# Double-buffered raw weight loads and an earlier ternary schedule in the `prepare` phase

A Trainium2 kernel in raw Bass, reviewed for correctness before it was run.

## The reference

~~~python
import numpy as np
import jax
import jax.numpy as jnp
def _softmax(x, axis=-1):
    return jax.nn.softmax(x, axis=axis)
def _gelu(x):
    return jax.nn.gelu(x, approximate=True)
def _silu(x):
    return jax.nn.silu(x)
def _sigmoid(x):
    return jax.nn.sigmoid(x)
def _layernorm(x, axis=-1, eps=1e-05):
    m = jnp.mean(x, axis=axis, keepdims=True)
    v = jnp.var(x, axis=axis, keepdims=True)
    return (x - m) / jnp.sqrt(v + eps)
def _scatter_add(tgt, idx, src, axis=0):
    return tgt.at[idx].add(src)
def _segment_sum(src, seg, n):
    return jax.ops.segment_sum(src, seg, n)
kernel_name = 'mk_seq_postln_d1_jaxref_r4_eefe30'
def setup_inputs(seed: int=0):
    np.random.seed(seed)
    _w = jnp.asarray
    def _L0_attn_setup():
        import jax, jax.numpy as jnp
        import numpy as np
        D_MODEL = 512
        NUM_HEADS = 16
        HEAD_DIM = D_MODEL // NUM_HEADS
        LAYER_IDX = 0
        NUM_LAYERS = 13
        REINIT_LAMBDA = 0.8
        def _heads(t, B, S):
            return t.reshape(B, S, NUM_HEADS, HEAD_DIM).transpose(0, 2, 1, 3)
        key = jax.random.key(seed)
        ks = jax.random.split(key, 8)
        B, S = (2, 512)
        x = jax.random.normal(ks[0], (B, S, D_MODEL), dtype=jnp.float32)
        init = 1.0 / np.sqrt(D_MODEL)
        def w(k):
            return jax.random.uniform(k, (D_MODEL, D_MODEL), dtype=jnp.float32, minval=-init, maxval=init)
        lam_init = REINIT_LAMBDA * ((LAYER_IDX + 1) / NUM_LAYERS)
        return {'x': x, 'q1_w': w(ks[1]), 'k1_w': w(ks[2]), 'q2_w': w(ks[3]), 'k2_w': w(ks[4]), 'v_w': w(ks[5]), 'o_w': w(ks[6]), 'lambda_param': jnp.full((NUM_HEADS,), lam_init, dtype=jnp.float32)}
    _L0_attn_in = _L0_attn_setup()
    def _L0_ffn_setup():
        import jax, jax.numpy as jnp
        import numpy as np
        D_MODEL = 512
        HIDDEN = int(2 * D_MODEL * 4 / 3)
        def ternary_quant(w):
            s = jnp.mean(jnp.abs(w))
            q = jnp.clip(jnp.round(w / s), -1.0, 1.0) * s
            return w + jax.lax.stop_gradient(q - w)
        key = jax.random.key(seed)
        k0, k1, k2, k3 = jax.random.split(key, 4)
        x = jax.random.normal(k0, (4, 1024, D_MODEL), dtype=jnp.float32)
        std_in = 1.0 / np.sqrt(D_MODEL)
        std_h = 1.0 / np.sqrt(HIDDEN)
        w1 = jax.random.uniform(k1, (HIDDEN, D_MODEL), jnp.float32, -std_in, std_in)
        w3 = jax.random.uniform(k2, (HIDDEN, D_MODEL), jnp.float32, -std_in, std_in)
        w2 = jax.random.uniform(k3, (D_MODEL, HIDDEN), jnp.float32, -std_h, std_h)
        return {'x': x, 'w1': w1, 'w3': w3, 'w2': w2}
    _L0_ffn_in = _L0_ffn_setup()
    _d = {'L0_attn_x': _L0_attn_in['x'], 'L0_attn_q1_w': _L0_attn_in['q1_w'], 'L0_attn_k1_w': _L0_attn_in['k1_w'], 'L0_attn_q2_w': _L0_attn_in['q2_w'], 'L0_attn_k2_w': _L0_attn_in['k2_w'], 'L0_attn_v_w': _L0_attn_in['v_w'], 'L0_attn_o_w': _L0_attn_in['o_w'], 'L0_attn_lambda_param': _L0_attn_in['lambda_param'], 'L0_ffn_w1': _L0_ffn_in['w1'], 'L0_ffn_w3': _L0_ffn_in['w3'], 'L0_ffn_w2': _L0_ffn_in['w2']}
    _x0 = _d['L0_attn_x']
    _d['L0_attn_x'] = jax.random.normal(jax.random.fold_in(jax.random.key(seed), 1), (2, 1024, 512), dtype=_x0.dtype)
    del _x0
    return _d
def reference(L0_attn_x, L0_attn_q1_w, L0_attn_k1_w, L0_attn_q2_w, L0_attn_k2_w, L0_attn_v_w, L0_attn_o_w, L0_attn_lambda_param, L0_ffn_w1, L0_ffn_w3, L0_ffn_w2):
    def _L0_attn_ref(x, q1_w, k1_w, q2_w, k2_w, v_w, o_w, lambda_param):
        import jax, jax.numpy as jnp
        import numpy as np
        D_MODEL = 512
        NUM_HEADS = 16
        HEAD_DIM = D_MODEL // NUM_HEADS
        LAYER_IDX = 0
        NUM_LAYERS = 13
        REINIT_LAMBDA = 0.8
        def _heads(t, B, S):
            return t.reshape(B, S, NUM_HEADS, HEAD_DIM).transpose(0, 2, 1, 3)
        B, S, _ = x.shape
        q1 = _heads(x @ q1_w.T, B, S)
        k1 = _heads(x @ k1_w.T, B, S)
        q2 = _heads(x @ q2_w.T, B, S)
        k2 = _heads(x @ k2_w.T, B, S)
        v = _heads(x @ v_w.T, B, S)
        scale = jnp.sqrt(jnp.float32(HEAD_DIM))
        attn1 = jax.nn.softmax(jnp.einsum('bhqd,bhkd->bhqk', q1, k1) / scale, axis=-1)
        attn2 = jax.nn.softmax(jnp.einsum('bhqd,bhkd->bhqk', q2, k2) / scale, axis=-1)
        lam = lambda_param.reshape(1, NUM_HEADS, 1, 1)
        out = jnp.einsum('bhqk,bhkd->bhqd', attn1 - lam * attn2, v)
        out = out.transpose(0, 2, 1, 3).reshape(B, S, D_MODEL)
        return out @ o_w.T
    def _L0_ffn_ref(x, w1, w3, w2):
        import jax, jax.numpy as jnp
        import numpy as np
        D_MODEL = 512
        HIDDEN = int(2 * D_MODEL * 4 / 3)
        def ternary_quant(w):
            s = jnp.mean(jnp.abs(w))
            q = jnp.clip(jnp.round(w / s), -1.0, 1.0) * s
            return w + jax.lax.stop_gradient(q - w)
        w1q = ternary_quant(w1)
        w3q = ternary_quant(w3)
        w2q = ternary_quant(w2)
        h1 = jnp.einsum('bsd,hd->bsh', x, w1q)
        h3 = jnp.einsum('bsd,hd->bsh', x, w3q)
        g = jax.nn.silu(h1) * h3
        return jnp.einsum('bsh,dh->bsd', g, w2q)
    x = L0_attn_x
    x = _layernorm(x + _L0_attn_ref(x, L0_attn_q1_w, L0_attn_k1_w, L0_attn_q2_w, L0_attn_k2_w, L0_attn_v_w, L0_attn_o_w, L0_attn_lambda_param), axis=-1)
    x = _layernorm(x + _L0_ffn_ref(x, L0_ffn_w1, L0_ffn_w3, L0_ffn_w2), axis=-1)
    return x
_drawn_inputs = setup_inputs
def setup_inputs(seed=0):
    import zlib
    import numpy as np
    out = dict(_drawn_inputs(seed))
    spreads = {'L0_attn_lambda_param': (0.0615384615957737, 0.6)}
    factors = {'L0_attn_q1_w': 8.0,
     'L0_attn_k1_w': 7.967,
     'L0_attn_q2_w': 8.0,
     'L0_attn_k2_w': 8.0,
     'L0_attn_v_w': 4.791,
     'L0_attn_o_w': 4.723}
    for name, (base, spread) in spreads.items():
        noise = np.random.default_rng([zlib.crc32(name.encode()), seed]).standard_normal(out[name].shape)
        drawn = base * np.exp(spread * noise) if base else spread * noise
        out[name] = jnp.asarray(drawn.astype(out[name].dtype))
    for name, factor in factors.items():
        out[name] = (out[name] * factor).astype(out[name].dtype)
    return out
~~~

## The kernel before

This version passed the check below.

Parts that the change does not touch are left out, as marked.

~~~python
from contextlib import ExitStack
import concourse.bass as bass
from concourse import mybir
F32 = mybir.dt.float32
F32R = mybir.dt.float32r
F16 = mybir.dt.float16
ALU = mybir.AluOpType
ACT = mybir.ActivationFunctionType
AX = mybir.AxisListType
P = 128
B, S, D = 2, 1024, 512
H, DH = 16, 32
HIDDEN = int(2 * D * 4 / 3)
T = B * S
KC = D // P
FC = -(-HIDDEN // P)
HP = FC * P
LAST = HIDDEN - (FC - 1) * P
G = P // DH
NG = H // G
QB = 512
NQB = S // QB
SC = S // P
QT = QB // P
UNITS = QT * G
NSTEP = B * NQB * NG
NBLK = B * NQB
MATS = 4
NW = MATS + 1
EPS = 1e-5
SCORE_SCALE = float(DH) ** -0.5
XSCALE = 1024.0
GSCALE = 2.0 ** -24
def scopes(nc, ctx, sems=None):
    def sb(name, shape, dt):
        return ctx.enter_context(nc.sbuf_tensor(name, shape, dt))
    def sem(name):
        return (sems or ctx).enter_context(nc.semaphore(name))
    return sb, sem
SIDE = 6
PV_SLOT = {2: 3, 6: 0, 10: 1, 14: 2}
JOB_SLOT = {u: k for k, u in enumerate((3, 4, 5, 7, 8, 9, 11, 12, 13, 15))}
NJOB = len(JOB_SLOT)
JOBS = [("qk", m, tb) for m in range(MATS) for tb in range(S // 512)] + [("v", MATS, tb) for tb in range(S // 512)]
GATES = -(-FC // 2)
GATE_SLOT = {u: k for k, u in enumerate((5, 7, 8, 9, 11, 12))}
F0 = NG
NTILE = NSTEP - F0
class Projections:
    def __init__(self, nc, ctx, sems, xT, w5, qk, vs, psum):
# ... lines 51 to 65 left out
        self.product, self.got_hi, self.got_lo = (sem("p_" + n) for n in ("product", "got_hi", "got_lo"))
        self.stored = [sem(f"p_stored{i}") for i in range(2)]
    def load_x(self, sp, b):
        if b:
# ... lines 70 to 73 left out
    def load_w(self, sp, j, first):
        if not first:
            sp.wait_ge(self.w_lo_ok, NW * j)
        sp.dma_start(self.w_raw[:].rearrange("p m c f -> p (m c f)"),
                     self.w5[bass.ds(j % NG, 1)].rearrange("a p n -> p (a n)")).then_inc(self.w_in, 16)
    def split_x_hi(self, act, b, c):
        act.wait_ge(self.x_in[c], 16 * (b + 1))
# ... lines 81 to 118 left out
    def take_hi(self, act, j, k, bank, first):
        kind, m, tb = JOBS[k]
        act.wait_ge(self.product, NJOB * j + k + 1)
        if not (first and k < 2):
            act.wait_ge(self.stored[k % 2], (NJOB // 2) * 32 * j + k // 2 * 32)
        if kind == "v":
            self.nc.scalar.activation(self.out_v[:, k % 2, 0:256], self.psum[:, bank, 0:256], ACT.Copy).then_inc(self.got_hi, 1)
# ... lines 126 to 137 left out
    def store(self, sp, j, b, k):
# ... lines 139 to 142 left out
        if kind == "qk":
            for part, stage in ((1, self.out_lo), (0, self.out_hi)):
                sp.dma_start(self.qk[b, m, part, bass.ds(f, P), tb * 512:(tb + 1) * 512],
                             stage[:, k % 2, :].bitcast(F32)).then_inc(self.stored[k % 2], 16)
        else:
            for c in (1, 0):
                sp.dma_start(self.vs[b, tb * 512 + c * 256:tb * 512 + (c + 1) * 256, bass.ds(f, P)].rearrange("(q p) f -> p q f", p=P),
                             self.out_v[:, k % 2, c * 256:(c + 1) * 256].rearrange("p (q f) -> p q f", q=2)).then_inc(self.stored[k % 2], 16)
class FeedForward:
    def __init__(self, nc, ctx, sems, x, oT, wq, wod, facs, ident, out, psum):
# ... lines 153 to 205 left out
        self.down = sem("f_down")
        self.stored = sem("f_stored")
    def load_weights(self, sp):
        for dst, src, done in ((self.wo_hi[:].rearrange("p c d -> p (c d)").bitcast(F32), self.wod[0], self.wo_in),
# ... lines 210 to 214 left out
    def load(self, sp, t):
        sp.dma_start(self.o_raw[:], self.oT[:, bass.ds(t * P, P)].rearrange("(c p) t -> p c t", p=P)).then_inc(self.x_in, 16)
        sp.dma_start(self.res[:], self.x[bass.ds(t * P, P), :]).then_inc(self.x_in, 16)
    def split_hi(self, act, t):
        act.wait_ge(self.x_in, 32 * t + 32)
        self.nc.scalar.activation(self.o_hi[:].rearrange("p c t -> p (c t)"), self.o_raw[:].rearrange("p c t -> p (c t)"),
                                  ACT.Copy).then_inc(self.o_hi_ok, 1)
    def split_lo(self, pool, t):
        pool.wait_ge(self.o_hi_ok, t + 1)
        self.nc.gpsimd.tensor_tensor(self.o_lo[:], self.o_raw[:], self.o_hi[:].bitcast(F32), ALU.subtract).then_inc(self.o_lo_ok, 1)
    def project(self, pe, t, bank, half):
        if half == 0:
            pe.wait_ge(self.o_lo_ok, t + 1)
        products = [(op, wp, c) for op, wp in ((self.o_hi, self.wo_hi), (self.o_hi, self.wo_lo), (self.o_lo, self.wo_hi))
                    for c in range(KC)]
        for n in range(half * 6, half * 6 + 6):
            op, wp, c = products[n]
            last = self.nc.tensor.matmul(self.psum[:, bank, :], op[:, c, :], wp[:, c, :], start=n == 0, stop=n == 3 * KC - 1)
        if half:
            last.then_inc(self.projected, 1)
    def moments(self, dve, t, ln, step, stat):
        dve.wait_ge(step, 3 * t + 1)
        self.nc.vector.bn_stats(self.stats[:, ln, :], self.z[:, ln, :]).then_inc(step, 1)
        dve.wait_ge(step, 3 * t + 2)
        self.nc.vector.memset(self.pause[:], 0.0)
        self.nc.vector.bn_aggr(self.mv[:, ln, :], self.stats[:, ln, :]).then_inc(step, 1)
        dve.wait_ge(step, 3 * t + 3)
        self.nc.vector.tensor_scalar(self.mv[:, ln, 1:2], self.mv[:, ln, 1:2], EPS, None, ALU.add).then_inc(stat, 1)
    def power(self, pool, t, ln, stat, done):
        pool.wait_ge(stat, t + 1)
        self.nc.gpsimd.tensor_tensor(self.rstd[:, ln:ln + 1], self.mv[:, ln, 1:2], self.expo[:], ALU.pow).then_inc(done, 1)
    def residual(self, dve, t, bank):
        dve.wait_ge(self.projected, t + 1)
        self.nc.vector.tensor_tensor(self.z[:, 0, :], self.psum[:, bank, :], self.res[:], ALU.add).then_inc(self.step1, 1)
        self.moments(dve, t, 0, self.step1, self.stat1)
    def norm1(self, dve, t):
        dve.wait_ge(self.pow1, t + 1)
        self.nc.vector.tensor_scalar(self.y[:], self.z[:, 0, :], self.mv[:, 0, 0:1], self.rstd[:, 0:1], ALU.subtract,
                                     ALU.mult).then_inc(self.y_ok, 1)
    def flip(self, pe, t, bank):
        pe.wait_ge(self.y_ok, t + 1)
        for c in range(KC):
            last = self.nc.tensor.transpose(self.psum[:, bank, c * P:(c + 1) * P], self.y[:, c * P:(c + 1) * P], self.ident[:])
        last.then_inc(self.flipped, 1)
    def y_parts_hi(self, act, t, bank):
        act.wait_ge(self.flipped, t + 1)
        self.nc.scalar.activation(self.y_hi[:].rearrange("p c t -> p (c t)"), self.psum[:, bank, :], ACT.Copy,
                                  scale=XSCALE).then_inc(self.y_hi_ok, 1)
    def y_parts_lo(self, dve, t, bank):
        dve.wait_ge(self.y_hi_ok, t + 1)
        self.nc.vector.scalar_tensor_tensor(self.y_lo[:].rearrange("p c t -> p (c t)"), self.psum[:, bank, :], XSCALE,
                                            self.y_hi[:].rearrange("p c t -> p (c t)"), ALU.mult, ALU.subtract).then_inc(self.y_lo_ok, 1)
    def gate_width(self, q):
        return min(2, FC - 2 * q) * P
    def hidden_pair(self, pe, t, q, bank, m):
        if q == 0 and m == 0:
            pe.wait_ge(self.y_lo_ok, t + 1)
        for f in range(self.gate_width(q) // P):
            n = 0
            for part in (self.y_hi, self.y_lo):
                for c in range(KC):
                    last = self.nc.tensor.matmul(self.psum[:, bank, m * 256 + f * P:m * 256 + (f + 1) * P],
                                                 self.w13[:, m, c, (2 * q + f) * P:(2 * q + f + 1) * P], part[:, c, :],
                                                 start=n == 0, stop=n == 2 * KC - 1)
                    n += 1
        if m:
            last.then_inc(self.hidden, 1)
    def tanh(self, act, t, q, bank):
        w = self.gate_width(q)
        act.wait_ge(self.hidden, GATES * t + q + 1)
        if q >= 2:
            act.wait_ge(self.halved, GATES * t + q - 1)
        self.nc.scalar.activation(self.th[:, q % 2, 0:w], self.psum[:, bank, 0:w], ACT.Tanh, scale=self.facs[:, 0:1]).then_inc(self.tanhed, 1)
    def gate(self, dve, t, q, bank):
        w = self.gate_width(q)
        dve.wait_ge(self.tanhed, GATES * t + q + 1)
        self.nc.vector.scalar_tensor_tensor(self.half_gate[:, 0:w], self.th[:, q % 2, 0:w], 1.0, self.psum[:, bank, 0:w],
                                            ALU.add, ALU.mult).then_inc(self.halved, 1)
    def gate2(self, dve, t, q, bank):
        w = self.gate_width(q)
        if q >= 2:
            dve.wait_ge(self.g_lo_ok, GATES * t + q - 1)
        dve.wait_ge(self.halved, GATES * t + q + 1)
        self.nc.vector.scalar_tensor_tensor(self.gated[:, q % 2, 0:w], self.half_gate[:, 0:w], GSCALE,
                                            self.psum[:, bank, 256:256 + w], ALU.mult, ALU.mult).then_inc(self.gate_ok, 1)
    def gate_hi(self, act, t, q):
        w = self.gate_width(q)
        act.wait_ge(self.gate_ok, GATES * t + q + 1)
        self.nc.scalar.activation(self.g_hi[:, 2 * q:2 * q + w // P, :].rearrange("p c t -> p (c t)"), self.gated[:, q % 2, 0:w],
                                  ACT.Copy).then_inc(self.g_hi_ok, 1)
    def gate_lo(self, pool, t, q):
        w = self.gate_width(q)
        pool.wait_ge(self.g_hi_ok, GATES * t + q + 1)
        self.nc.gpsimd.tensor_tensor(self.g_lo[:, 2 * q:2 * q + w // P, :].rearrange("p c t -> p (c t)"), self.gated[:, q % 2, 0:w],
                                     self.g_hi[:, 2 * q:2 * q + w // P, :].rearrange("p c t -> p (c t)"), ALU.subtract).then_inc(self.g_lo_ok, 1)
    def back(self, pe, t, bank, piece):
        chunks = range(3 * piece, min(FC, 3 * piece + 3))
        pe.wait_ge(self.g_lo_ok, GATES * t + chunks[-1] // 2 + 1)
        for f in chunks:
            for part in (self.g_hi, self.g_lo):
                last = self.nc.tensor.matmul(self.psum[:, bank, :], part[:, f, :], self.w2[:, f, :],
                                             start=f == 0 and part is self.g_hi, stop=f == FC - 1 and part is self.g_lo)
        if piece == 3:
            last.then_inc(self.down, 1)
    def residual2(self, dve, t, bank):
        dve.wait_ge(self.down, t + 1)
        self.nc.vector.scalar_tensor_tensor(self.z[:, 1, :], self.psum[:, bank, :], self.facs[:, 1:2], self.y[:], ALU.mult,
                                            ALU.add).then_inc(self.step2, 1)
        self.moments(dve, t, 1, self.step2, self.stat2)
    def norm2(self, dve, t):
        dve.wait_ge(self.pow2, t + 1)
        self.nc.vector.tensor_scalar(self.fin[:], self.z[:, 1, :], self.mv[:, 1, 0:1], self.rstd[:, 1:2], ALU.subtract,
                                     ALU.mult).then_inc(self.fin_ok, 1)
    def store(self, sp, t):
        sp.wait_ge(self.fin_ok, t + 1)
        sp.dma_start(self.out[bass.ds(t * P, P), :], self.fin[:]).then_inc(self.stored, 16)
def prepare(nc, ctx, proj, wff, woT, wq, wod, facs, ones):
    sb, sem = scopes(nc, ctx)
    N = KC * HP
    raw = sb("q_raw", [P, N], F32)
    below = sb("q_below", [P, N], F16)
    tern = sb("q_tern", [P, N], F16)
    part = sb("q_part", [P, 1], F32)
    half = sb("q_half", [P, 2], F32)
    wo_raw = sb("q_wo_raw", [P, KC * D], F32)
    wo_hi = sb("q_wo_hi", [P, KC * D], F32R)
    wo_lo = sb("q_wo_lo", [P, KC * D], F32R)
    raw_in, summed, reduced, halved, compared, ternary, stored, wo_in, wo_hi_ok, wo_lo_ok, ones_ok, facs_ok = (
        sem("q_" + n) for n in ("raw_in", "summed", "reduced", "halved", "compared", "ternary", "stored", "wo_in",
                                "wo_hi_ok", "wo_lo_ok", "ones_ok", "facs_ok"))
    BANKS = 5
    sum_bank = proj.psum[:, 7, 0:1]
    with nc.Block() as block:
        @block.sync
        def _(sp):
            proj.load_w(sp, 0, True)
            proj.load_x(sp, 0)
            sp.dma_start(wo_raw[:].rearrange("p (c d) -> p c d", c=KC), woT.rearrange("(c p) d -> p c d", p=P)).then_inc(wo_in, 16)
            def stores(j, other=None):
                for k in range(NJOB):
                    if k == 2:
                        proj.load_w(sp, j + 1, False)
                    proj.store(sp, j, 0, k)
                    if other is not None:
                        other(k)
            stores(0)
            sp.wait_ge(wo_lo_ok, 1)
            sp.dma_start(wod[0], wo_hi[:].bitcast(F32)).then_inc(stored, 16)
            sp.dma_start(wod[1], wo_lo[:].bitcast(F32)).then_inc(stored, 16)
            proj.load_x(sp, 1)
            with sp.Fori(1, NG) as j:
                def ternary_traffic(k):
                    if k == 3:
                        sp.wait_ge(stored, 32 * j)
                    if k < 4:
                        c = slice(k * N // 4, (k + 1) * N // 4)
                        sp.dma_start(raw[:, c], wff[bass.ds(j - 1, 1), :, c].rearrange("a p n -> p (a n)")).then_inc(raw_in, 16)
                    if k == NJOB - 1:
                        sp.wait_ge(ternary, j)
                        for n in range(2):
                            sp.dma_start(wq[bass.ds(j - 1, 1), :, n * N // 2:(n + 1) * N // 2].rearrange("a p n -> p (a n)"),
                                         tern[:, n * N // 2:(n + 1) * N // 2]).then_inc(stored, 16)
                stores(j, ternary_traffic)
            sp.wait_ge(stored, 32 * NG)
        @block.gpsimd
        def _(pool):
            nc.gpsimd.memset(ones[:], 1.0).then_inc(ones_ok, 1)
            proj.split_w_lo(pool, 0, 0)
            proj.split_x_lo(pool, nc.gpsimd, 0, 3, proj.x_lo_pool)
            for m in range(1, NW):
                proj.split_w_lo(pool, 0, m)
            with pool.Fori(1, NG + 1) as j:
                for m in range(NW):
                    proj.split_w_lo(pool, j, m)
        @block.scalar
        def _(act):
            for m in range(NW):
                proj.split_w_hi(act, 0, m, True)
            for c in range(KC):
                proj.split_x_hi(act, 0, c)
            def group(j, first):
                for k in range(NJOB):
                    proj.take_hi(act, j, k, k % BANKS, first)
                    if k >= NJOB - NW:
                        proj.split_w_hi(act, j + 1, k - (NJOB - NW), False)
            group(0, True)
            act.wait_ge(wo_in, 16)
            nc.scalar.activation(wo_hi[:], wo_raw[:], ACT.Copy).then_inc(wo_hi_ok, 1)
            with act.Fori(1, NG) as j:
                group(j, False)
        @block.vector
        def _(dve):
            nc.vector.memset(facs[:, 1:2], 4.0 / (XSCALE * XSCALE * GSCALE)).then_inc(facs_ok, 1)
            for c in (0, 1, 2):
                proj.split_x_lo(dve, nc.vector, 0, c, proj.x_lo_dve)
            for k in range(NJOB):
                proj.take_lo(dve, 0, k, k % BANKS)
            dve.wait_ge(wo_hi_ok, 1)
            nc.vector.tensor_tensor(wo_lo[:], wo_raw[:], wo_hi[:].bitcast(F32), ALU.subtract).then_inc(wo_lo_ok, 1)
            with dve.Fori(1, NG) as j:
                for k in range(NJOB):
                    proj.take_lo(dve, j, k, k % BANKS)
                    if k == 4:
                        dve.wait_ge(raw_in, 64 * j)
                        nc.vector.tensor_reduce(part[:], raw[:], axis=AX.X, op=ALU.add,
                                                apply_absolute_value=True).then_inc(summed, 1)
                    if k == 7:
                        dve.wait_ge(reduced, j)
                        for n, sign in enumerate((0.5, -0.5)):
                            nc.vector.tensor_scalar(half[:, n:n + 1], sum_bank, sign / (HIDDEN * D), None, ALU.mult).then_inc(halved, 1)
                        dve.wait_ge(halved, 2 * j)
                        nc.vector.tensor_scalar(below[:], raw[:], half[:, 1:2], None, ALU.is_lt).then_inc(compared, 1)
                        nc.vector.tensor_scalar(facs[:, 0:1], half[:, 0:1], 1.0 / XSCALE, None, ALU.mult)
                        dve.wait_ge(facs_ok, j)
                        nc.vector.tensor_tensor(facs[:, 1:2], facs[:, 1:2], half[:, 0:1], ALU.mult).then_inc(facs_ok, 1)
                    if k == 8:
                        dve.wait_ge(compared, j)
                        nc.vector.scalar_tensor_tensor(tern[:], raw[:], half[:, 0:1], below[:], ALU.is_gt,
                                                       ALU.subtract).then_inc(ternary, 1)
        @block.tensor
        def _(pe):
            pe.wait_ge(proj.x_lo_dve, 3)
            pe.wait_ge(proj.x_lo_pool, 1)
            pe.wait_ge(ones_ok, 1)
            for k in range(NJOB):
                if k >= BANKS:
                    pe.wait_ge(proj.got_lo, k - BANKS + 1)
                proj.multiply(pe, 0, k, k % BANKS)
            with pe.Fori(1, NG) as j:
                for k in range(NJOB):
                    pe.wait_ge(proj.got_lo, NJOB * j + k - BANKS + 1)
                    proj.multiply(pe, j, k, k % BANKS)
                    if k == 6:
                        pe.wait_ge(summed, j)
                        nc.tensor.matmul(sum_bank, ones[:], part[:], start=True, stop=True).then_inc(reduced, 1)
def attention(nc, ctx, lam, qk, vs, oT, ones, ident, psum, proj, ffn):
    sb, sem = scopes(nc, ctx)
    k_st = sb("k_st", [3 * DH, G, 2, S], F32R)
    q_st = sb("q_st", [3 * DH, G, 2, QB], F32R)
    v_st = sb("v_st", [P, SC, P], F32)
    e = sb("e", [P, 2, 2, S], F32)
    mix = sb("mix", [P, 2, S], F32)
    mixT = sb("mixT", [P, 2, SC, G, P], F32)
    nmax = sb("nmax", [P, 2, 2], F32)
    sums = sb("sums", [P, UNITS, 2], F32)
    rsum = sb("rsum", [P, UNITS], F32)
    rsum2 = sb("rsum2", [P, UNITS], F32)
    coef = sb("coef", [P, UNITS], F32)
    nlam = sb("nlam", [P, NSTEP * G], F32)
    nlam4 = sb("nlam4", [P, G], F32)
    lam_raw = sb("lam_raw", [P, H], F32)
    rep = sb("rep", [P, G, DH], F32)
    rT = sb("rT", [P, P], F32)
    o_out = sb("o_out", [P, 2, P], F32)
    score_bank = [psum[:, 2 * a:2 * a + 2, :] for a in range(2)]
    flip_bank = [psum[:, 4 + i, :] for i in range(2)]
    pv_bank = psum[:, SIDE, 0:P]
    r_bank = psum[:, SIDE, P:2 * P]
    stack_in = [sem(f"a_stack_in{h}") for h in range(G)]
    scored = [sem(f"a_scored{a}") for a in range(2)]
    maxed = [sem(f"a_maxed{a}") for a in range(2)]
    exped = [sem(f"a_exped{a}") for a in range(2)]
    stored = [sem(f"a_stored{i}") for i in range(2)]
    (v_in, inverted, inverted2, weighted, combined, flipped, evacuated, pv_done, rep_ready, rep_flipped, rT_ready, o_ready,
     lam_in, lam_step) = (sem("a_" + n) for n in (
         "v_in", "inverted", "inverted2", "weighted", "combined", "flipped", "evacuated", "pv_done", "rep_ready",
         "rep_flipped", "rT_ready", "o_ready", "lam_in", "lam_step"))
    def is_first(i):
        return isinstance(i, int) and i == 0
    def load_stack(sp, i, h):
        b, tb, g = i // (NQB * NG), (i // NG) % NQB, i % NG
        for stack, kind, parts, tokens in ((q_st, 0, (0, 0, 1), bass.ds(tb * QB, QB)), (k_st, 1, (0, 1, 0), slice(0, S))):
            for slot, part in enumerate(parts):
                src = qk[bass.ds(b, 1), kind::2, part, bass.ds(g * P + h * DH, DH), tokens]
                sp.dma_start(stack[slot * DH:(slot + 1) * DH, h, :, :].bitcast(F32),
                             src.rearrange("b a f t -> f (b a) t")).then_inc(stack_in[h], 16)
    def load_v(sp, i):
        if not is_first(i):
            sp.wait_ge(pv_done, QT * i)
        b, g = i // (NQB * NG), i % NG
        sp.dma_start(v_st[:], vs[bass.ds(b, 1), :, bass.ds(g * P, P)].rearrange("a (c p) f -> p (a c) f", p=P)).then_inc(v_in, 16)
    def store_o(sp, i, q):
        sp.wait_ge(o_ready, QT * i + q + 1)
        dst = oT[bass.ds((i % NG) * P, P), bass.ds((i // NG) * QB + q * P, P)]
        sp.dma_start(dst, o_out[:, q % 2, :]).then_inc(stored[q % 2], 16)
    def exponentials(act, i, u, a):
        n = UNITS * i + u
        act.wait_ge(maxed[a], n + 1)
        if not (is_first(i) and u < 2):
            act.wait_ge(combined, n - 1)
        nc.scalar.activation(e[:, a, u % 2, :], score_bank[a].rearrange("p b k -> p (b k)"), ACT.Exp,
                             bias=nmax[:, a, u % 2:u % 2 + 1], accum_out=sums[:, u, a:a + 1]).then_inc(exped[a], 1)
    def evacuate(act, i, u, t):
        if is_first(i) and u < 2:
            return
        m = (u - 2) % UNITS
        q, h = divmod(m, G)
        n = UNITS * i + u - 2
        if t == 0 and h == 0 and not (is_first(i) and m < 2 * G):
            act.wait_ge(pv_done, QT * i + q - 1)
        act.wait_ge(flipped, 2 * n + t + 1)
        nc.scalar.activation(mixT[:, q % 2, t * 4:t * 4 + 4, h, :],
                             flip_bank[t].rearrange("p (c q) -> p c q", q=P), ACT.Copy).then_inc(evacuated, 1)
    def take_r(act, qn, first):
        act.wait_ge(rep_flipped, qn + 1)
        if not first:
            act.wait_ge(o_ready, qn)
        nc.scalar.activation(rT[:], r_bank, ACT.Copy).then_inc(rT_ready, 1)
    def maximum(dve, i, u, a):
        dve.wait_ge(scored[a], UNITS * i + u + 1)
        nc.vector.tensor_reduce(nmax[:, a, u % 2:u % 2 + 1], score_bank[a], axis=AX.XY, op=ALU.max,
                                negate=True).then_inc(maxed[a], 1)
    def invert(dve, i, u):
        if is_first(i) and u == 0:
            return
        m = (u - 1) % UNITS
        n = UNITS * i + u - 1
        if m == 0:
            dve.wait_ge(lam_step, i + 2)
        for a in range(2):
            dve.wait_ge(exped[a], n + 1)
        nc.vector.reciprocal(rsum2[:, m:m + 1], sums[:, m, 1:2]).then_inc(inverted2, 1)
    def weigh(dve, i, u):
        if is_first(i) and u == 0:
            return
        m = (u - 1) % UNITS
        n = UNITS * i + u - 1
        dve.wait_ge(inverted2, n + 1)
        nc.vector.scalar_tensor_tensor(coef[:, m:m + 1], sums[:, m, 0:1], nlam4[:, m % G:m % G + 1], rsum2[:, m:m + 1],
                                       ALU.mult, ALU.mult).then_inc(weighted, 1)
        if m % G == G - 1:
            nc.vector.reciprocal(rsum[:, m - G + 1:m + 1], sums[:, m - G + 1:m + 1, 0]).then_inc(inverted, 1)
    def combine(dve, i, u):
        if is_first(i) and u == 0:
            return
        m = (u - 1) % UNITS
        n = UNITS * i + u - 1
        dve.wait_ge(weighted, n + 1)
        if not (is_first(i) and u < 3):
            dve.wait_ge(flipped, 2 * (n - 1))
        nc.vector.scalar_tensor_tensor(mix[:, m % 2, :], e[:, 1, m % 2, :], coef[:, m:m + 1], e[:, 0, m % 2, :],
                                       ALU.mult, ALU.add).then_inc(combined, 1)
    def scale_o(dve, i, q, qn):
        dve.wait_ge(pv_done, qn + 1)
        dve.wait_ge(rT_ready, qn + 1)
        if not (is_first(i) and q < 2):
            dve.wait_ge(stored[q % 2], 16 * (qn // 2) if isinstance(qn, int) else 16 * (QT // 2) * (i if q < 3 else i - 1) + 16 * (q // 2))
        nc.vector.tensor_tensor(o_out[:, q % 2, :], pv_bank, rT[:], ALU.mult).then_inc(o_ready, 1)
    def replicate(pool, qn, q):
# ... lines 564 to 568 left out
    def scores(pe, i, u, a):
# ... lines 570 to 575 left out
        for kb in range(S // 512):
            last = nc.tensor.matmul(score_bank[a][:, kb, :], q_st[:, h, a, q * P:(q + 1) * P],
                                    k_st[:, h, a, kb * 512:(kb + 1) * 512], start=True, stop=True)
        last.then_inc(scored[a], 1)
    def flip(pe, i, u, t):
# ... lines 581 to 721 left out
    def vector_step(dve, i, side):
        t = i - F0
        for u in range(UNITS):
            gate = GATE_SLOT.get(u - 1) if side == "feed" else None
            q = pv_slots(i).get(u - 1)
            maximum(dve, i, u, 0)
            invert(dve, i, u)
            if gate is not None:
                ffn.gate(dve, t, gate, SIDE + (u - 1) % 2)
            elif q is not None and q < 3:
                scale_o(dve, i, q, QT * i + q)
            elif q == 3 and not is_first(i):
                scale_o(dve, i, q, QT * i - 1)
            weigh(dve, i, u)
            if gate is not None:
                ffn.gate2(dve, t, gate, SIDE + (u - 1) % 2)
            maximum(dve, i, u, 1)
# ... lines 739 to 757 left out
    def gpsimd_step(pool, i, side):
        if side == "project" and not is_first(i):
            proj.split_w_lo(pool, i + NG, NW - 1)
        if not is_first(i):
            pool.wait_ge(weighted, UNITS * i)
        nc.gpsimd.tensor_tensor(nlam4[:], nlam[:, bass.ds(i * G, G)], ones[:, 0:G], ALU.mult).then_inc(lam_step, 1)
        if not is_first(i):
            replicate(pool, QT * i - 1, 3)
# ... lines 766 to 789 left out
    def sync_step(sp, i, side, last=False):
        if side == "feed" and is_tile_first(i):
            sp.wait_ge(proj.product, 2 * NG * NJOB)
            sp.wait_ge(proj.w_lo_ok, 2 * NG * NW)
            sp.wait_ge(proj.got_lo, 2 * NG * NJOB)
            for s in proj.stored:
                sp.wait_ge(s, 2 * NG * NJOB * 16)
            ffn.load(sp, 0)
            ffn.load_weights(sp)
        for u in range(UNITS):
# ... lines 800 to 813 left out
            if side == "feed" and u == 10:
                if not is_tile_first(i):
                    sp.wait_ge(ffn.stored, 16 * (i - F0))
                sp.wait_ge(ffn.step1, 3 * (i - F0) + 1)
                sp.wait_ge(stored[0], 16 * 2 * i + 16)
                sp.wait_ge(stored[1], 16 * 2 * i)
                ffn.load(sp, i - F0 + 1)
            if u >= UNITS - G + 1 and not last:
# ... lines 822 to 837 left out
    QL = QT * NSTEP - 1
    TL = NTILE - 1
    with nc.Block() as block:
        @block.sync
        def _(sp):
            sp.dma_start(lam_raw[:], lam.partition_broadcast(P)).then_inc(lam_in, 16)
            for s in proj.stored:
                sp.wait_ge(s, NG * NJOB * 16)
            for h in range(G):
# ... lines 847 to 852 left out
            with sp.Fori(F0 + 1, NSTEP - 1) as i:
                sync_step(sp, i, "feed")
            sync_step(sp, NSTEP - 1, "feed", last=True)
            store_o(sp, NSTEP - 1, 3)
            ffn.store(sp, TL)
            sp.wait_ge(ffn.stored, 16 * NTILE)
            for half in range(2):
                sp.wait_ge(stored[half], 16 * 2 * NSTEP)
            sp.wait_ge(ffn.x_in, 32 * (NTILE + 1))
        @block.gpsimd
# ... lines 863 to 896 left out
def last_block(nc, ctx, x, oT, ffn, facs, ident, out, psum):
    w13, w2, wo_hi, wo_lo = ffn.w13, ffn.w2, ffn.wo_hi, ffn.wo_lo
    sb, sem = scopes(nc, ctx)
    TT = QB // P
# ... lines 901 to 918 left out
    (x_in, o_hi_ok, o_lo_ok, projected, stat, powed, normed, dve_step, flipped, y_hi_ok, y_lo_ok,
     hidden, tanhed, gate_ok, g_hi_ok, g_lo_ok, down, stored, const_ok, hidden_used) = (sem("l_" + n) for n in (
         "x_in", "o_hi_ok", "o_lo_ok", "projected", "stat", "powed", "normed", "dve_step",
         "flipped", "y_hi_ok", "y_lo_ok", "hidden", "tanhed", "gate_ok", "g_hi_ok", "g_lo_ok", "down", "stored", "const_ok", "hidden_used"))
    with nc.Block() as block:
        @block.sync
        def _(sp):
            sp.dma_start(o_raw[:], oT[:, T0:T].rearrange("(c p) t -> p c t", p=P)).then_inc(x_in, 16)
            sp.dma_start(res[:], x[T0:T, :].rearrange("(c p) d -> p c d", p=P)).then_inc(x_in, 16)
            for tt in range(TT):
                sp.wait_ge(normed, TT + tt + 1)
                sp.dma_start(out[T0 + tt * P:T0 + (tt + 1) * P, :], z[:, tt, :]).then_inc(stored, 16)
            sp.wait_ge(stored, 16 * TT)
        @block.gpsimd
        def _(pool):
# ... lines 934 to 962 left out
        def _(dve):
            def moments(ln, tt, base, count):
# ... lines 965 to 969 left out
                dve.wait_ge(dve_step, base + 3)
                nc.vector.tensor_scalar(mv[:, ln, tt, 1:2], mv[:, ln, tt, 1:2], EPS, None, ALU.add).then_inc(stat, 1)
            def normalise(ln, tt, dst, count):
                dve.wait_ge(powed, count)
# ... lines 974 to 977 left out
            for tt in range(TT):
                dve.wait_ge(projected, tt + 1)
                nc.vector.tensor_tensor(z[:, tt, :], psum[:, 6 + tt % 2, :], res[:, tt, :], ALU.add).then_inc(dve_step, 1)
                moments(0, tt, 3 * tt, 0)
                if tt:
# ... lines 983 to 988 left out
            for f in range(FC):
# ... lines 990 to 992 left out
                nc.vector.scalar_tensor_tensor(gated[:, f % 2, :], th[:, f % 2, :], 1.0, psum[:, 2 + 2 * (f % 2), :],
                                               ALU.add, ALU.mult).then_inc(hidden_used, 1)
                dve.wait_ge(hidden, 2 * f + 2)
                dve.wait_ge(hidden_used, f + 1)
                nc.vector.scalar_tensor_tensor(gated[:, f % 2, :], gated[:, f % 2, :], GSCALE, psum[:, 3 + 2 * (f % 2), :],
                                               ALU.mult, ALU.mult).then_inc(gate_ok, 1)
            for tt in range(TT):
                dve.wait_ge(down, tt + 1)
                nc.vector.scalar_tensor_tensor(z[:, tt, :], psum[:, 6 + tt % 2, :], facs[:, 1:2], y[:, tt, :], ALU.mult,
                                               ALU.add).then_inc(dve_step, 1)
                moments(1, tt, 3 * (TT + tt), 0)
                if tt:
# ... lines 1005 to 1007 left out
        def _(pe):
# ... lines 1009 to 1027 left out
            for f in range(FC):
                if f >= 2:
                    pe.wait_ge(gate_ok, f - 1)
                for m in range(2):
                    n = 0
                    for part in (y_hi, y_lo):
                        for c in range(KC):
                            last = nc.tensor.matmul(psum[:, 2 + m + 2 * (f % 2), :], w13[:, m, c, f * P:(f + 1) * P],
                                                    part[:, c, :], start=n == 0, stop=n == 2 * KC - 1)
                            n += 1
                    last.then_inc(hidden, 1)
            pe.wait_ge(g_lo_ok, FC)
            for tt in range(TT):
                if tt >= 2:
                    pe.wait_ge(dve_step, 3 * (TT + tt - 2) + 1)
                n = 0
                for part in (g_hi, g_lo):
                    for f in range(FC):
                        last = nc.tensor.matmul(psum[:, 6 + tt % 2, :], part[:, f, tt * P:(tt + 1) * P], w2[:, f, :],
                                                start=n == 0, stop=n == 2 * FC - 1)
                        n += 1
                last.then_inc(down, 1)
def build(nc, x, xT, w5, woT, lam, wff, out):
    qk = nc.dram_tensor("qk_parts", [B, MATS, 2, D, S], F32, kind="Internal").ap()
    vs = nc.dram_tensor("v_rows", [B, S, D], F32, kind="Internal").ap()
    oT = nc.dram_tensor("o_T", [D, T], F32, kind="Internal").ap()
    wq = nc.dram_tensor("w_ternary", [3, P, KC * HP], F16, kind="Internal").ap()
    wod = nc.dram_tensor("wo_parts", [2, P, KC * D], F32, kind="Internal").ap()
    with ExitStack() as whole:
        sb, sem = scopes(nc, whole)
        psum = whole.enter_context(nc.psum_tensor("psum", [P, 8, 512], F32))
# ... lines 1059 to 1070 left out
        with ExitStack() as region:
            proj = Projections(nc, region, sems, xT, w5, qk, vs, psum)
            with ExitStack() as ctx:
                prepare(nc, ctx, proj, wff, woT, wq, wod, facs, ones)
        with ExitStack() as region:
            ffn = FeedForward(nc, region, sems, x, oT, wq, wod, facs, ident, out, psum)
            with nc.sbuf_tensor("filler", [P, max(0, proj.size - ffn.size) // 4], F32), ExitStack() as ctx:
# ... lines 1078 to 1080 left out
def kernel(**inputs):
# ... lines 1082 to 1085 left out
    def padded(w, shape):
        out = np.zeros(shape, w.dtype)
        out[tuple(slice(0, n) for n in w.shape)] = w
        return out
    def on_partitions(w):
        return w.reshape(-1, P, w.shape[1]).transpose(1, 0, 2).reshape(P, -1)
    wT = np.stack([a[f"attn_{n}_w"].T for n in ("q1", "k1", "q2", "k2", "v")])
    laid = {
# ... lines 1094 to 1097 left out
        "lam": a["attn_lambda_param"],
        "wff": np.stack([on_partitions(padded(a["ffn_w2"].T, (HP, D))),
                         on_partitions(padded(a["ffn_w3"].T, (D, HP))),
                         on_partitions(padded(a["ffn_w1"].T, (D, HP)))]),
# ... lines 1102 to 1104 left out
    args = [nc.dram_tensor(f"in_{k}", v.shape, mybir.dt.from_np(v.dtype), kind="ExternalInput").ap() for k, v in laid.items()]
    out = nc.dram_tensor("out", (T, D), F32, kind="ExternalOutput").ap()
# ... lines 1107 to 1110 left out
~~~

## The change

The change prefetches the feed-forward weights one group ahead so that the ternary quantisation in `prepare` no longer waits for its own loads. `raw` grows to two halves: `wff[0]` is loaded before the loop, and each trip fills one half while VectorE works on the other. The absolute sum, the thresholds and the ternary compare move to jobs 1, 4 and 5, and the `wq` stores move to job 8. The wait that protects `tern` moves from the sync queue to VectorE.

~~~diff
--- before.py
+++ after.py
@@ -330,9 +330,9 @@
         sp.dma_start(self.out[bass.ds(t * P, P), :], self.fin[:]).then_inc(self.stored, 16)
 def prepare(nc, ctx, proj, wff, woT, wq, wod, facs, ones):
     sb, sem = scopes(nc, ctx)
     N = KC * HP
-    raw = sb("q_raw", [P, N], F32)
+    raw = sb("q_raw", [P, 2 * N], F32)
     below = sb("q_below", [P, N], F16)
     tern = sb("q_tern", [P, N], F16)
     part = sb("q_part", [P, 1], F32)
     half = sb("q_half", [P, 2], F32)
@@ -357,26 +357,27 @@
                     proj.store(sp, j, 0, k)
                     if other is not None:
                         other(k)
             stores(0)
+            for n in range(4):
+                sp.dma_start(raw[:, n * N // 4:(n + 1) * N // 4], wff[0, :, n * N // 4:(n + 1) * N // 4]).then_inc(raw_in, 16)
             sp.wait_ge(wo_lo_ok, 1)
             sp.dma_start(wod[0], wo_hi[:].bitcast(F32)).then_inc(stored, 16)
             sp.dma_start(wod[1], wo_lo[:].bitcast(F32)).then_inc(stored, 16)
             proj.load_x(sp, 1)
             with sp.Fori(1, NG) as j:
                 def ternary_traffic(k):
-                    if k == 3:
-                        sp.wait_ge(stored, 32 * j)
                     if k < 4:
-                        c = slice(k * N // 4, (k + 1) * N // 4)
-                        sp.dma_start(raw[:, c], wff[bass.ds(j - 1, 1), :, c].rearrange("a p n -> p (a n)")).then_inc(raw_in, 16)
-                    if k == NJOB - 1:
+                        sp.dma_start(raw[:, bass.ds((j % 2) * N + k * N // 4, N // 4)],
+                                     wff[bass.ds(j % (NG - 1), 1), :, k * N // 4:(k + 1) * N // 4].rearrange("a p n -> p (a n)")).then_inc(raw_in, 16)
+                    if k == 8:
                         sp.wait_ge(ternary, j)
                         for n in range(2):
                             sp.dma_start(wq[bass.ds(j - 1, 1), :, n * N // 2:(n + 1) * N // 2].rearrange("a p n -> p (a n)"),
                                          tern[:, n * N // 2:(n + 1) * N // 2]).then_inc(stored, 16)
                 stores(j, ternary_traffic)
             sp.wait_ge(stored, 32 * NG)
+            sp.wait_ge(raw_in, 64 * NG)
         @block.gpsimd
         def _(pool):
             nc.gpsimd.memset(ones[:], 1.0).then_inc(ones_ok, 1)
             proj.split_w_lo(pool, 0, 0)
@@ -411,26 +412,27 @@
                 proj.take_lo(dve, 0, k, k % BANKS)
             dve.wait_ge(wo_hi_ok, 1)
             nc.vector.tensor_tensor(wo_lo[:], wo_raw[:], wo_hi[:].bitcast(F32), ALU.subtract).then_inc(wo_lo_ok, 1)
             with dve.Fori(1, NG) as j:
+                w = raw[:, bass.ds((j - 1) % 2 * N, N)]
                 for k in range(NJOB):
                     proj.take_lo(dve, j, k, k % BANKS)
+                    if k == 1:
+                        dve.wait_ge(raw_in, 64 * j)
+                        nc.vector.tensor_reduce(part[:], w, axis=AX.X, op=ALU.add, apply_absolute_value=True).then_inc(summed, 1)
                     if k == 4:
-                        dve.wait_ge(raw_in, 64 * j)
-                        nc.vector.tensor_reduce(part[:], raw[:], axis=AX.X, op=ALU.add,
-                                                apply_absolute_value=True).then_inc(summed, 1)
-                    if k == 7:
                         dve.wait_ge(reduced, j)
                         for n, sign in enumerate((0.5, -0.5)):
                             nc.vector.tensor_scalar(half[:, n:n + 1], sum_bank, sign / (HIDDEN * D), None, ALU.mult).then_inc(halved, 1)
                         dve.wait_ge(halved, 2 * j)
-                        nc.vector.tensor_scalar(below[:], raw[:], half[:, 1:2], None, ALU.is_lt).then_inc(compared, 1)
+                        nc.vector.tensor_scalar(below[:], w, half[:, 1:2], None, ALU.is_lt).then_inc(compared, 1)
                         nc.vector.tensor_scalar(facs[:, 0:1], half[:, 0:1], 1.0 / XSCALE, None, ALU.mult)
                         dve.wait_ge(facs_ok, j)
                         nc.vector.tensor_tensor(facs[:, 1:2], facs[:, 1:2], half[:, 0:1], ALU.mult).then_inc(facs_ok, 1)
-                    if k == 8:
+                    if k == 5:
                         dve.wait_ge(compared, j)
-                        nc.vector.scalar_tensor_tensor(tern[:], raw[:], half[:, 0:1], below[:], ALU.is_gt,
+                        dve.wait_ge(stored, 32 * j)
+                        nc.vector.scalar_tensor_tensor(tern[:], w, half[:, 0:1], below[:], ALU.is_gt,
                                                        ALU.subtract).then_inc(ternary, 1)
         @block.tensor
         def _(pe):
             pe.wait_ge(proj.x_lo_dve, 3)
@@ -443,9 +445,9 @@
             with pe.Fori(1, NG) as j:
                 for k in range(NJOB):
                     pe.wait_ge(proj.got_lo, NJOB * j + k - BANKS + 1)
                     proj.multiply(pe, j, k, k % BANKS)
-                    if k == 6:
+                    if k == 4:
                         pe.wait_ge(summed, j)
                         nc.tensor.matmul(sum_bank, ones[:], part[:], start=True, stop=True).then_inc(reduced, 1)
 def attention(nc, ctx, lam, qk, vs, oT, ones, ident, psum, proj, ffn):
     sb, sem = scopes(nc, ctx)
~~~

## The check

The check is the build for the chip, then a run in the instruction-level simulator with its race detector on. The run must end, and the outputs must be finite and agree with the reference within bounds. The ways it can end:

A. it passes
B. a data race: two accesses to the same memory (SBUF, PSUM or DRAM) that nothing orders, a PSUM bank conflict among them
C. a semaphore race: a wait that different increments can meet, or an increment or clear that is not ordered with a wait and can change what the wait sees
D. deadlock or hang: instructions wait on each other for ever, whether the build finds the cycle, the simulator stops, or the run times out
E. NaN or inf turns up in an output or on the way
F. wrong values: finite, but they differ from the reference by more than the check allows
G. a read of memory that was never written or still holds another tile's data, or an access out of bounds
H. the build refuses the kernel: no space, an operand or instruction that the hardware rules do not allow, or a check of the builder such as low-precision accumulation
I. the chip stops the program with an error

## The review, before the run

**Space.** `raw` becomes 2 x 5632 fp32, or 45056 bytes per partition. With `below`, `tern` and the three `wo` tiles, `prepare` holds about 92 KB. `attention` holds about 113 KB above a filler that keeps at least `proj.size`, and it already fitted. Safe.

**Which half holds what.** The preload puts `wff[0]` in half 0.
- Trip 1 reads half 0 and loads `wff[1]` into half 1.
- Trip 2 reads half 1 and loads `wff[2]` into half 0.
- Trip 3 reads half 0 and loads `wff[0]` into half 1, a spare load.

The results go to `wq[j - 1]`, so the order w2, w3, w1 is kept, and so is the meaning of `facs`. The one index unlike the rest is `j % (NG - 1)`, a modulus of 3, where the other visible moduli of a `Fori` index are powers of two. That leaves a small build risk.

**Reuse of a half.** Batch j overwrites the half read in trip j-1. Sync waits `sp.wait_ge(ternary, j)` at k == 8 of the earlier trip, and that follows the last read by VectorE. Safe.

**`tern`.** VectorE now waits `dve.wait_ge(stored, 32 * j)`. The `wod` stores give 32 and each `wq` pair gives 32. The next pair is issued only after `ternary` j, which follows this wait, so no later increment can help to meet it. The total is 32 + 3 x 32 = 128 = `32 * NG`. Safe.

**`part` and `sum_bank`.** `summed` orders the reduce before the matmul. `reduced` orders the matmul before the threshold reads and before the next write of `part`. Bank 7 lies outside the five rotating banks. Safe.

**Progress.** TensorE issues job 4 before it waits for `summed`, which VectorE raises after job 1. VectorE takes job 4 before it waits for `reduced`. The batch that trip j needs was issued in trip j-1 or in the preload. No cycle found.

**`raw_in`, the place that deserves the least trust.** The total is right: 64 + 3 x 64 = 256, drained by `sp.wait_ge(raw_in, 64 * NG)`. The intermediate waits are the problem.

In the old version, batch j+1 could be issued only after `ternary` j, and VectorE had consumed batch j by then. One batch was in flight at a time. Now VectorE first waits for batch j-1 in trip j, at k == 1, after `take_lo(j, 0)` and `take_lo(j, 1)`.

Sync issues pieces 0 and 1 of batch j after `proj.store` of jobs 0 and 1. Those stores need those jobs' output, which both `take_lo` calls can supply before VectorE reaches its `raw_in` wait. Piece 2 must wait for job 2, which VectorE takes only after the wait.

So two new DMAs, 32 increments, can run beside `dve.wait_ge(raw_in, 64 * j)`. For j = 1 the wait asks for 64, while 64 preload increments and 32 from pieces 0 and 1 may all be arriving. A count of 48 + 16 meets it with a quarter of half 0 missing.

No sync wait between the preload and batch 1 proves that the preload landed. `wo_lo_ok` concerns other tiles. `ternary` j in trip j proves the consumption of batch j-1, not the arrival of batch j.

Issue order on one queue does not rescue this. The Trainium skill's page "DMA: Bandwidth & Descriptors" says that a transfer's engines finish independently, and that two transfers sharing a semaphore can satisfy a wait meant for the first. It asks for one semaphore per in-flight slot.

The visible code elsewhere follows that rule in places, with `p_stored{i}` and `a_stored{i}` by parity, `stack_in[h]` per head and `x_in[c]` per chunk. `raw_in` was not split by half. A detector that models completion this way should report the wait as open to different increments, even if the simulated timing delivers correct data.

**Numerics.** The arithmetic is unchanged. If the loads land in order, the values agree.

Chances: A 0.22, B 0.07, C 0.60, D 0.02, E 0.01, F 0.02, G 0.01, H 0.04, I 0.01.

Forecast: C.

## The result

The version failed with a semaphore race.

~~~text
SemaphoreRace: DVE (I-9423) waits for semaphore $116 q_raw_in >= 64, which can be met by SP (I-110) (incremented it to 16), SP (I-111) (incremented it to 32), SP (I-112) (incremented it to 48), SP (I-113) (incremented it to 64) and also by SP (I-112) (incremented it to 48), SP (I-113) (incremented it to 64), SP (I-159) (incremented it to 80), SP (I-183) (incremented it to 96): on hardware the wait may pass after either.
~~~

## The repair

A later version passed the same check. Against the failing version:

~~~diff
--- before.py
+++ after.py
@@ -360,18 +360,20 @@
             stores(0)
             for n in range(4):
                 sp.dma_start(raw[:, n * N // 4:(n + 1) * N // 4], wff[0, :, n * N // 4:(n + 1) * N // 4]).then_inc(raw_in, 16)
             sp.wait_ge(wo_lo_ok, 1)
             sp.dma_start(wod[0], wo_hi[:].bitcast(F32)).then_inc(stored, 16)
             sp.dma_start(wod[1], wo_lo[:].bitcast(F32)).then_inc(stored, 16)
             proj.load_x(sp, 1)
             with sp.Fori(1, NG) as j:
                 def ternary_traffic(k):
+                    if k == 0:
+                        sp.wait_ge(raw_in, 64 * j)
                     if k < 4:
                         sp.dma_start(raw[:, bass.ds((j % 2) * N + k * N // 4, N // 4)],
                                      wff[bass.ds(j % (NG - 1), 1), :, k * N // 4:(k + 1) * N // 4].rearrange("a p n -> p (a n)")).then_inc(raw_in, 16)
                     if k == 8:
                         sp.wait_ge(ternary, j)
                         for n in range(2):
                             sp.dma_start(wq[bass.ds(j - 1, 1), :, n * N // 2:(n + 1) * N // 2].rearrange("a p n -> p (a n)"),
                                          tern[:, n * N // 2:(n + 1) * N // 2]).then_inc(stored, 16)
                 stores(j, ternary_traffic)
~~~

## Why

The fault is that `raw_in` now counts two batches of loads that can be in flight together, while VectorE waits on it as if only one could be.

Every increment of `raw_in` comes from the sync queue, 16 per DMA. The preload before the loop issues four pieces of `wff[0]`, which bring the count to 16, 32, 48 and 64. These are I-110 to I-113 in the message. In trip 1 the loop issues the fifth and sixth DMAs on this semaphore, for k = 0 and k = 1. They bring the count to 80 and 96, and by that count they are I-159 and I-183.

VectorE's wait is `dve.wait_ge(raw_in, 64 * j)` at `if k == 1:`. The message says `>= 64`, so j is 1. Before that wait VectorE has run `take_lo` for jobs 0 and 1. Sync can therefore store those two jobs and go on to issue pieces 0 and 1 of the next batch. Exactly two extra DMAs appear in the message. That fits piece 2 having to wait for the store of job 2, which VectorE takes only after the wait; the body of `store` that would confirm this is partly left out.

Nothing on the sync queue between the preload and I-159 shows that the preload has landed. `sp.wait_ge(wo_lo_ok, 1)` concerns other tiles, and `sp.wait_ge(ternary, j)` comes later, at k == 8. So 64 can be I-110 + I-111 + I-112 + I-113. It can equally be I-112 + I-113 + I-159 + I-183, with the first two quarters of half 0 still missing.

The earlier version did not have this hole. It issued the next batch only after `sp.wait_ge(ternary, j)` at the end of the trip. VectorE had waited for the previous batch and read it by then, so one batch was in flight at a time.

In trips 2 and 3 `ternary` alone does not show that the earlier batch has landed. Batch j-1 is issued at k < 4 of trip j-1, and `ternary` of that trip proves that the batch before it was consumed, not that batch j-1 arrived. The tool reported only the first wait, so this part is read from the code, and whether the later waits are open too is not shown.

The repair adds two lines, `if k == 0:` and `sp.wait_ge(raw_in, 64 * j)`, ahead of the first piece of batch j. At that point sync has issued exactly 64 * j worth of increments and nobody else increments `raw_in`. The wait can only be met when all of them have arrived. No later increment exists until then, so VectorE's wait for 64 * j has a single meaning in every trip.

This is a cure, because it orders the new DMAs after the old data has landed. It adds no cycle: the awaited DMAs are already issued and wait for nothing. The double buffer remains, and batch j still loads while VectorE works on batch j-1.

The final drain, the new size of `raw`, the modulus `j % (NG - 1)`, the `stored` wait on VectorE and the moves of the compare and the matmul have nothing to do with the fault. The repair leaves them alone. One semaphore per half of `raw` would be another approach (not run).

The evidence does not settle whether the simulated data was ever wrong, since the detector stopped on the ordering alone.

## On a chip

It could do harm: the Trainium skill's page "DMA: Bandwidth & Descriptors" reports that a wait on a semaphore shared by two DMAs in flight was seen on trn2 to pass before the first had fully landed. Here the absolute sum would then read bytes of `raw` that had not arrived, and the threshold and the ternary weights could be wrong without an error. How often is not shown; the preload is issued before the other two DMAs, so it may be rare.

## The review in hindsight

The review was right, on both the letter and the line. The deciding step was to ask what sync can issue before VectorE reaches its wait. It counted "two new DMAs, 32 increments, can run beside `dve.wait_ge(raw_in, 64 * j)`", which is the pair the tool lists as I-159 and I-183.

It also checked the waits that might have closed the gap. It noted that "`ternary` j in trip j proves the consumption of batch j-1, not the arrival of batch j", and it did not let the correct total of 256 settle the intermediate waits.

Its example was 48 + 16, with a quarter of the half missing, while the tool's case is 32 + 32, with half missing. Both are combinations of the same six DMAs, so this is no real flaw.

## What to carry to other kernels

When a load is moved one trip ahead, recount its completion semaphore: list every increment that can be issued before the consumer's wait, not only the ones it is meant to count. If that list adds up to more than the threshold, and nothing holds the extra increments back until the intended ones have landed, the wait does not say which data arrived, even when the final total is right. Either have the issuing queue wait for the previous batch's full count before it issues the next, or give each in-flight buffer its own semaphore; either way, check separately that a buffer was consumed before it is refilled. A wait that proves a buffer was consumed does not prove that the next one has landed.
